# A change to a kernel

A Trainium2 kernel in raw Bass. Each change is traced through the code before it is run; then its result is given, and at the end why.

## The inputs

From the reference program:

~~~python
kernel_name = 'mk_gnn_preln_d2_gnn_r32_8db48f'
~~~

The reference program's inputs, by name, type and shape:

~~~text
x: float32 [625, 512]
src: int32 [10000]
dst: int32 [10000]
edge_type_3: int32 [10000]
node_type_3: int32 [625]
L0_gnn_W_rel: float32 [3, 512, 512]
L0_gnn_b_rel: float32 [3, 512]
L0_gnn_W_self: float32 [3, 512, 512]
L0_gnn_b_self: float32 [3, 512]
L1_gnn_W_qkv: float32 [1536, 512]
L1_gnn_b_qkv: float32 [1536]
L1_gnn_W_ff: float32 [512, 512]
L1_gnn_b_ff: float32 [512]
~~~

## The kernel

This version passes the check below. Parts that the changes do not touch are left out, as marked.

~~~python
from contextlib import ExitStack
import concourse.bass as bass
from concourse import mybir
F32 = mybir.dt.float32
F32R = mybir.dt.float32r
F16 = mybir.dt.float16
F8 = mybir.dt.float8e4
U32 = mybir.dt.uint32
I32 = mybir.dt.int32
ALU = mybir.AluOpType
ACT = mybir.ActivationFunctionType
AX = mybir.AxisListType
P = 128
BIG = 1.0e30
EPS = 1e-5
EXACT16 = 2048
def gnn_kernel(nc, x_d, src_d, dst_d, etype_d, ntype_d, wrel_d, brel_d, wself_d, bself_d,
               wqkv_d, bqkv_d, wff_d, bff_d, out_d):
    N, D = x_d.shape
    E = src_d.shape[0]
    R = wrel_d.shape[0]
    T = wself_d.shape[0]
    DK = 64
    H = D // DK
    KD = D // P
    NT = -(-N // P)
    NP = NT * P
    LAST = N - (NT - 1) * P
    EVEN = LAST // 16 * 16
    EL = 125
    EC = E // EL
# ... lines 32 to 38 stand in the diff
    SORTED = NT + T - 1
    SP = SORTED * P
    KEYS = NT * R * WIN
    SCALE = float(DK) ** -0.5
    BG = 32
    BROWS = 2 * BG + R + T
    NS, NPR = 3, 6
    assert (N, D, E, R, T) == (625, 512, 10000, 3, 3) and EC * EL == E
    with ExitStack() as ctx:
        def sb(name, shape, dt):
            return ctx.enter_context(nc.sbuf_tensor(name, shape, dt))
        def sem(name):
            return ctx.enter_context(nc.semaphore(name))
        xs = sb("xs", [P, NT, D], F32)
        ident = sb("ident", [P, P], F32)
        ident_r = sb("ident_r", [P, P], F32R)
        ident16 = sb("ident16", [P, P], F16)
        bhl = sb("bhl", [BROWS, D], F32R)
        bv_rows = sb("bv_rows", [P, D], F32)
        bff_rows = sb("bff_rows", [P, D], F32)
# ... lines 59 to 66 left out
        cnt6 = sb("cnt6", [BROWS, NP], F32R)
        bqkv_r = sb("bqkv_r", [3 * KD, P], F32)
        bqk = sb("bqk", [P, 2 * KD], F32)
# ... lines 70 to 77 left out
        place_u = sb("place_u", [P, NT], U32)
        stats = sb("stats", [P, NT, 6], F32)
        mv = sb("mv", [P, 2, NT, 2], F32)
# ... lines 81 to 89 left out
        Z_BYTES = 2 * KD * NP * 4
        W_BYTES = 2 * KD * D * 4
        RAW_BYTES = KD * D * 4
        ctx.enter_context(nc.sbuf_tensor("arena", [P, 167936 // 4], F32))
        arena0 = nc.sbuf_base - 167936
        def place(name, offset, shape, dt):
            return nc.alloc_sbuf_tensor_at(name, shape, dt, offset=arena0 + offset)
        o_z1, o_z0 = 0, Z_BYTES
        o_w = 2 * Z_BYTES
# ... lines 99 to 107 stand in the diff
        raw = [place(f"raw{i}", o_raw + i * RAW_BYTES, [P, KD, D], F32) for i in range(2)]
        h16 = place("h16", o_r4, [P, 2, NT, D], F16)
        adjT = place("adjT", o_r4 + 10240, [P, NT, R, NP], F16)
        adjT_res = place("adjT_res", o_r4 + 29440, [P, NT, R, NP], F8)
# ... lines 112 to 116 left out
        picked = place("picked", o_r4 + 55808, [P, 2, NW * G], F32)
        picked_row = place("picked_row", o_r4 + 61504, [P, NW * G], F16)
        pick = place("pick", o_r4 + 56768, [EC, NW, G], F32)
        pick_iota = place("pick_iota", o_r4 + 57248, [EC, NW, G], F32)
        tiles_i = place("tiles_i", o_r4 + 57728, [EC, 2, EL], I32)
        mcount = place("mcount", o_r4 + 39040, [P, 2, 512], F32)
        edges_f = place("edges_f", o_r4 + 58752, [EC, 3, EL], F32)
        below = place("below", o_r4 + 60256, [P, P], F32)
        ones = place("ones", o_r4 + 60768, [P, P], F32)
        bounds = place("bounds", o_r4 + 64000, [1, 3, 32], I32)
        bounds_f = place("bounds_f", o_r4 + 64384, [1, 4, 32], F32)
        tile_iota = place("tile_iota", o_r4 + 61280, [P, 8], F32)
        full = place("full", o_r4 + 61312, [P, NT], F32)
# ... lines 130 to 136 stand in the diff
        wqkvT = place("wqkvT", o_r4, [P, 2, KD, 3 * D], F32R)
        wffT = place("wffT", o_r4 + 49152, [P, 2, KD, D], F32R)
        q_st = place("q_st", o_z0, [P, H, NP], F32R)
# ... lines 140 to 149 left out
        sorted_d = nc.dram_tensor("sorted_rows", [SP, D], F32, kind="Internal").ap()
        self_d = nc.dram_tensor("self_rows", [SP, D], F32, kind="Internal").ap()
        norm_hl = place("norm_hl", o_r4 + 35328, [P, 2, H, DK], F32R)
        banks = ctx.enter_context(nc.psum_tensor("banks", [P, 8, 512], F32))
        s_fill = sem("s_fill")
# ... lines 155 to 157 left out
        s_x = sem("s_x")
        s_bias = sem("s_bias")
# ... lines 160 to 162 left out
        s_raw = [sem("s_raw0"), sem("s_raw1")]
        s_keys = sem("s_keys")
# ... lines 165 to 174 left out
        s_whole = sem("s_whole")
        s_adj = sem("s_adj")
        s_type = sem("s_type")
        s_place = sem("s_place")
# ... lines 179 to 187 stand in the diff
        s_factor = sem("s_factor")
        s_std = sem("s_std")
        s_y0 = sem("s_y0")
        s_y = sem("s_y")
        s_h16hi = sem("s_h16hi")
        s_whi = sem("s_whi")
        s_wlo = sem("s_wlo")
# ... lines 195 to 201 stand in the diff
        s_h16lo = sem("s_h16lo")
        s_mask = sem("s_mask")
# ... lines 204 to 222 left out
        s_xb = sem("s_xb")
        s_fin = sem("s_fin")
# ... lines 225 to 233 stand in the diff
            schedule += [("gemm", 1, it)] + wt_units[3 * it:3 * it + 3]
        schedule += [("wt", 3, 0), ("wt", 3, 1)]
        for it in range(NT):
# ... lines 237 to 240 left out
            if it == 0:
                schedule += [("wt", 3, 2), ("wt", 3, 3)]
# ... lines 243 to 260 stand in the diff
        def m_cols(part):
            return (0, 4 * P) if part == 0 else (4 * P, P)
# ... lines 263 to 271 left out
        for it in range(NT):
# ... lines 273 to 297 left out
        def _(sp):
# ... lines 299 to 301 left out
            sp.dma_start(xs[:, 0:NT - 1, :], x_d[0:(NT - 1) * P, :].rearrange("(t p) d -> p t d", p=P)
                         ).then_inc(s_x, 16)
            sp.dma_start(xs[0:EVEN, NT - 1, :], x_d[(NT - 1) * P:(NT - 1) * P + EVEN, :]).then_inc(s_x, 16)
            sp.dma_start(xs[EVEN:LAST, NT - 1, :], x_d[(NT - 1) * P + EVEN:N, :]).then_inc(s_x, 16)
            sp.wait_ge(s_x, 48)
# ... lines 307 to 327 stand in the diff
                elif q < R + 3:
                    w = wqkv_d[(q - R) * D:(q - R + 1) * D, :].rearrange("(k p) n -> p k n", p=P)
# ... lines 330 to 341 left out
        def _(pool):
# ... lines 343 to 356 left out
            nc.gpsimd.memset(picked[:], 0.0).then_inc(s_fill, 1)
            nc.gpsimd.iota(iota[:], [[1, KEYS]], base=1, channel_multiplier=0,
                           allow_small_or_imprecise_dtypes=True).then_inc(s_fill, 1)
            nc.gpsimd.memset(edge_keys[:], 0.0).then_inc(s_fill, 1)
# ... lines 361 to 367 stand in the diff
                           allow_small_or_imprecise_dtypes=True).then_inc(s_fill, 1)
            nc.gpsimd.iota(full[:], [[P, NT]], base=0, channel_multiplier=0,
                           allow_small_or_imprecise_dtypes=True).then_inc(s_fill, 1)
            pool.wait_ge(s_fill, 17)
# ... lines 372 to 374 left out
            nc.gpsimd.memset(sel6[:], 0.0).then_inc(s_fill, 1)
            nc.gpsimd.memset(mask6[:], 0.0).then_inc(s_fill, 1)
            nc.gpsimd.memset(eps_c[:], EPS).then_inc(s_fill, 1)
            pool.wait_ge(s_fill, 20)
# ... lines 379 to 385 stand in the diff
            pool.wait_ge(s_zero, 16)
            for it in range(NT):
                pool.wait_ge(s_y0, it + 1)
                nc.gpsimd.indirect_dma_start(sorted_d, bass.IndirectOffsetOnAxis(ap=place_u[:, it:it + 1], axis=0),
                                             in0[:, it, :], None).then_inc(s_scat, 16)
            for it in range(NT):
# ... lines 392 to 406 stand in the diff
                pool.wait_ge(s_ln, n + 1)
# ... lines 408 to 415 stand in the diff
                nc.gpsimd.tensor_tensor(xs[:, it, :], xs[:, it, :], bff_rows[:], ALU.add).then_inc(s_xb, 1)
            pool.wait_ge(s_xb, NT)
# ... lines 418 to 431 left out
        def _(act):
            act.dma_start(edges_i[:, 2, :], etype_d.rearrange("(c p) -> c p", p=EL)).then_inc(s_edges, 16)
            act.wait_ge(s_fill, 1)
            act.dma_start(ntype_i[0:NT - 1, :], ntype_d[0:(NT - 1) * P].rearrange("(t p) -> t p", p=P)
# ... lines 436 to 453 stand in the diff
                                     bias=eps_c[:]).then_inc(s_std, 1)
            def store_window(w):
                act.wait_ge(s_slot, G * (w + 1))
                nc.scalar.activation(adjT[:, :, :, w * WIN:(w + 1) * WIN],
                                     banks[:, w % 2, 0:NT * R * WIN].rearrange("p (t r i) -> p t r i", t=NT, r=R),
                                     ACT.Copy).then_inc(s_adj, 1)
            act.wait_ge(s_fill, FILLS)
# ... lines 461 to 480 stand in the diff
                    return
                act.wait_ge(s_unit, number[u] + 1)
                if kind == "h2T":
                    it = u[1]
                    ins = nc.scalar.activation(h2T[:, 0, :, it * P:(it + 1) * P],
# ... lines 486 to 496 stand in the diff
                    if u == ("wt", 0, 0):
                        act.wait_ge(s_mask, len(m_units))
                    to = wqkvT[:, 0, kt, g * D:(g + 1) * D] if g < 3 else wffT[:, 0, kt, :]
                    ins = nc.scalar.activation(to, bank(u), ACT.Copy)
                else:
                    _, a, half = u
# ... lines 503 to 512 left out
            def pipe_copy(u):
                kind, t = u
                act.wait_ge(s_pipe, pipe_no[u] + 1)
                if kind == "turn":
                    to = hsT[:, t % 4]
# ... lines 518 to 541 stand in the diff
                    if n_ln >= 2:
# ... lines 543 to 545 left out
                    n_ln += 1
# ... lines 547 to 554 stand in the diff
                                         scale=rstd[:, 1, it, 1:2]).then_inc(s_y, 1)
# ... lines 556 to 606 left out
        def _(dve):
            links = [0]
            def chain(ins):
                links[0] += 1
                ins.then_inc(s_chain, 1)
                dve.wait_ge(s_chain, links[0])
# ... lines 613 to 652 left out
            def window_bounds():
                dve.wait_ge(s_prep, 4)
                brow = banks[0:1, 3, 0:2 * NW]
                chain(nc.vector.tensor_copy(bounds_f[:, 0:2, 0:NW], brow.rearrange("p (b w) -> p b w", b=2)))
                chain(nc.vector.scalar_tensor_tensor(out=bounds_f[:, 2, 0:NW], in0=bounds_f[:, 0, 0:NW], scalar=1.0,
                                                     in1=bounds_f[:, 1, 0:NW], op0=ALU.add, op1=ALU.max))
                chain(nc.vector.tensor_tensor(bounds_f[:, 3, 0:NW], bounds_f[:, 2, 0:NW], bounds_f[:, 0, 0:NW],
                                              ALU.subtract))
                chain(nc.vector.tensor_reduce(bounds_f[:, 3, NW:NW + 1], bounds_f[:, 3, 0:NW], AX.X, ALU.max))
                nc.vector.tensor_copy(bounds[:, 2, 0:NW + 1], bounds_f[:, 3, 0:NW + 1]).then_inc(s_keys, 1)
                nc.vector.tensor_copy(bounds[:, 0, 0:NW], bounds_f[:, 0, 0:NW]).then_inc(s_keys, 1)
                nc.vector.tensor_copy(bounds[:, 1, 0:NW], bounds_f[:, 2, 0:NW]).then_inc(s_keys, 1)
            def chunk_keys():
                nc.vector.tensor_copy(edge_keys[0:EL, :, 0:EC], banks[0:EL, 2, 192:192 + 2 * EC]
                                      .rearrange("p (k c) -> p k c", k=2)).then_inc(s_keys, 1)
# ... lines 668 to 670 left out
            def type_masks():
                dve.wait_ge(s_prep, 5)
                for t in range(T):
                    nc.vector.tensor_scalar(type_mask[:, :, t], banks[:, 4, 400:400 + NT], float(t), None,
                                            ALU.is_equal).then_inc(s_type, 1)
# ... lines 676 to 688 left out
            def tile_types():
                chain(nc.vector.tensor_scalar(tile_off[:, 0, :], tile_iota[0:1, :], type_base[0:1, 1:2], None,
                                              ALU.is_ge))
                chain(nc.vector.scalar_tensor_tensor(out=tile_off[:, 1, :], in0=tile_iota[0:1, :],
                                                     scalar=type_base[0:1, 2:3], in1=tile_off[:, 0, :],
                                                     op0=ALU.is_ge, op1=ALU.add))
                nc.vector.tensor_scalar(tile_off_i[:], tile_off[:, 1, :], float(KD * D), None, ALU.mult
                                        ).then_inc(s_place, 1)
            def masks():
                dve.wait_ge(s_fill, FILLS)
                dve.wait_ge(s_type, 1 + T)
                for g in range(3):
                    nc.vector.tensor_copy(mask6[:, :, g * BG + R:g * BG + R + T], type_mask[:]
# ... lines 702 to 709 stand in the diff
                nc.vector.scalar_tensor_tensor(out=shift[:, layer, t0:t1], in0=mv[:, layer, t0:t1, 0], scalar=-1.0,
                                               in1=rstd[:, layer, t0:t1, 1], op0=ALU.mult, op1=ALU.mult
                                               ).then_inc(s_factor, 1)
# ... lines 713 to 717 left out
            def hot_group(w):
                par = w % 2
                if w >= 2:
                    dve.wait_ge(s_slot, G * (w - 1))
                nc.vector.tensor_tensor(row_hot[:, par], iota[:, 0:P].unsqueeze(1).broadcast_to([P, G, P]),
                                        picked_row[:, w * G:(w + 1) * G].unsqueeze(2).broadcast_to([P, G, P]),
                                        ALU.is_equal)
                for k in range(G):
                    n = w * G + k
                    key_one_hot(key_hot[:, par, k, :], picked[:, 1, n:n + 1], w).then_inc(s_hot, 1)
# ... lines 728 to 748 left out
            def unit_part(u):
# ... lines 750 to 760 left out
                elif kind == "cnt":
                    half = u[1]
                    cols = slice(half * HALF, (half + 1) * HALF)
                    lo_rows = slice(2 * BG, BROWS)
                    chain(nc.vector.tensor_copy(cnt6[:, cols], b[0:BROWS, 0:HALF]))
                    nc.vector.tensor_tensor(cnt6[lo_rows, cols], b[lo_rows, 0:HALF],
                                            cnt6[lo_rows, cols].bitcast(F32), ALU.subtract).then_inc(s_ufree, 1)
# ... lines 768 to 775 stand in the diff
                    to = (lambda part: wqkvT[:, part, kt, g * D:(g + 1) * D]) if g < 3 else \
                         (lambda part: wffT[:, part, kt, :])
                    nc.vector.tensor_tensor(to(1), b, to(0).bitcast(F32), ALU.subtract).then_inc(s_ufree, 1)
                elif kind == "m":
                    _, it, part = u
                    n = m_units.index(u)
                    c0, cn = m_cols(part)
# ... lines 783 to 824 left out
            dve.wait_ge(s_keys, PICKED)
# ... lines 826 to 858 stand in the diff
                    dve.wait_ge(s_bhi, 1)
# ... lines 860 to 865 stand in the diff
                    dve.wait_ge(s_self, 16 * NT)
# ... lines 867 to 869 left out
                    chain(nc.vector.scalar_tensor_tensor(out=xs[:, it, :], in0=self_sum[:, it, :], scalar=0.0,
                                                         in1=xs[:, it, :], op0=ALU.max, op1=ALU.add))
# ... lines 872 to 880 stand in the diff
                if kind == "smax":
# ... lines 882 to 931 left out
        def _(pe):
# ... lines 933 to 961 left out
            def first_chunks(w):
                if w >= 2:
                    pe.wait_ge(s_adj, w - 1)
                for k in range(G):
# ... lines 966 to 972 stand in the diff
               stop=True, skip_group_check=True)
# ... lines 974 to 978 left out
            def all_chunks():
                with pe.If(widest > G):
                    pe.wait_ge(s_adj, NW)
                    for w in range(NW):
# ... lines 983 to 985 left out
                        mm(banks[:, w % 2, 500:501], ident16[:], ident16[:, 0:1], start=True, stop=True,
                           skip_group_check=True)
                        with pe.Fori(0, count, F):
                            pe.wait_ge(s_further, pe.snap(filled, min_val=1, max_val=1 << 20))
                            pe.reg_add(filled, filled, F)
                            for k in range(F):
                                mm(banks[:, w % 2, 0:KEYS], further_row[:, k, :], further_key[:, k, :],
                                   start=False, stop=True, skip_group_check=True).then_inc(s_taken, 1)
                        mm(banks[:, w % 2, 500:501], ident16[:], ident16[:, 0:1], start=False, stop=True,
                           skip_group_check=True).then_inc(s_again, 1)
# ... lines 996 to 1018 stand in the diff
                kind = u[0]
# ... lines 1020 to 1027 left out
                elif kind == "cnt":
                    half = u[1]
                    cols = slice(half * HALF, (half + 1) * HALF)
# ... lines 1031 to 1035 left out
                    for it in range(NT):
                        a, z = max(it * P, half * HALF), min((it + 1) * P, (half + 1) * HALF)
                        if a < z:
                            mm(b[0:BROWS, a - half * HALF:z - half * HALF], mask6[:, it, :],
                               ident16[:, a - it * P:z - it * P], start=(a == half * HALF), stop=False,
                               skip_group_check=True)
# ... lines 1042 to 1046 left out
                    for r in range(R):
                        for jt in range(NT):
                            ins = mm(b[0:BROWS, 0:HALF], sel6[:, r, :], adjT[:, jt, r, cols], start=False,
                                     stop=(r == R - 1 and jt == NT - 1), skip_group_check=True)
# ... lines 1051 to 1057 stand in the diff
                    def add(adj, pick, start, stop):
                        for n, (p, jt) in enumerate(pick):
                            ins = mm(b[:, 0:HALF], h16[:, p, jt, feats], adj[:, jt, r, cols],
                                     start=(start and n == 0), stop=(stop and n == len(pick) - 1),
                                     skip_group_check=True)
                        return ins
# ... lines 1064 to 1071 left out
                    def add(adj, pick, start, stop):
                        for n, (r, jt) in enumerate(pick):
                            rows = (jt - tiles[0]) * P
                            ins = mm(b[:, rows:rows + P], adj[:, jt, r, it * P:(it + 1) * P], ident16[:],
                                     start=(start and n == 0), stop=(stop and n == len(pick) - 1),
                                     skip_group_check=True)
                        return ins
# ... lines 1079 to 1106 left out
            def gemm(to, lhs, it, weights, c0, cn, start=True):
                n = 0
                for kt in range(KD):
                    for pl, pw in PASSES:
                        ins = mm(to, lhs[:, pl, kt, it * P:(it + 1) * P], weights[:, pw, kt, c0:c0 + cn],
# ... lines 1112 to 1154 stand in the diff
                    it, h = divmod(n, H)
                    if n < H and n % 2 == 0:
# ... lines 1157 to 1243 left out
~~~

## The check

Each version is built for the chip and then run in the instruction-level simulator with its race detector on. The run must end, and the outputs must be finite and agree with the reference within bounds. A version can fail by a data race, a semaphore race, a deadlock, NaN or inf, wrong values, a read of memory that it has not written, or a refusal by the build. The simulator fills memory that was never written with NaN and refuses most reads of bytes that still belong to an earlier tile.

## Change 1, to the kernel above

~~~diff
--- before.py
+++ after.py
@@ -32,7 +32,6 @@
     WIN = 32
     NW = NP // WIN
     G, F = 6, 1
-    PIPE_FROM, PIPE_OVER = 8, 11
     HALF = NP // 2
     NK = N + N % 2
     KEY_COLS = (HALF, NK - HALF)
@@ -99,9 +98,13 @@
         o_raw = o_w + 2 * W_BYTES
         o_r4 = o_raw + 2 * RAW_BYTES + 2048
         o_ss = o_r4 + 4 * 4 * D * 2 * 4
-        hs = place("hs", o_z1, [P, SORTED, D], F32)
+        HS = 5
+        hs = place("hs", o_z1, [P, HS, D], F32)
+        y0 = [place("y0_hi", o_ss, [P, NT, D], F32R), place("y0_lo", o_z1 + 10240, [P, NT, D], F32R)]
         w_self = place("w_self", o_w, [P, T * KD * D], F32)
         hsT = place("hsT", o_w + T * KD * D * 4, [P, 4, KD, P], F32)
+        hT = [place("hT_hi", o_w + 16384, [P, KD, NP], F32R), place("hT_lo", o_z0 + 10240, [P, KD, NP], F32R)]
+        w0 = [place("w0_hi", o_raw + RAW_BYTES, [P, KD, D], F32R), place("w0_lo", o_raw, [P, KD, D], F32R)]
         zT = [place("zT_even", o_z0, [P, 2, KD, NP], F32R), place("zT_odd", o_z1, [P, 2, KD, NP], F32R)]
         h2T = place("h2T", o_z1, [P, 2, KD, NP], F32R)
         w_hl = [place(f"w_hl{i}", o_w + i * W_BYTES, [P, 2, KD, D], F32R) for i in range(2)]
@@ -130,7 +133,9 @@
         above = place("above", o_r4 + 61344, [P, T, NT], F32)
         place_f = place("place_f", o_r4 + 61408, [P, NT, T], F32)
         place_n = place("place_n", o_r4 + 61472, [P, NT], F32)
-        zero_rows = place("zero_rows", o_ss, [P, D], F32)
+        zero_fill = adjT_res[:].rearrange("p t r i -> p (t r i)").bitcast(F32)
+        adj32 = place("adj32", o_r4 + 39040, [P, NT, NP], F32R)
+        res32 = place("res32", o_r4 + 51840, [P, NT, P], F32R)
         mlog = place("mlog", o_r4 + 43136, [P, 2, 512], F32)
         self_sum = place("self_sum", o_ss, [P, NT, D], F32)
         in0 = place("in0", o_z0, [P, NT, D], F32)
@@ -179,9 +184,15 @@
         s_wself = [sem(f"s_wself{t}") for t in range(T)]
         s_zero = sem("s_zero")
         s_scat = sem("s_scat")
-        s_hs = [sem("s_hs0"), sem("s_hs1")]
+        s_hs = [sem(f"s_hs{i}") for i in range(5)]
         s_pipe = sem("s_pipe")
         s_pcopy = sem("s_pcopy")
+        s_plow = sem("s_plow")
+        s_w0hi = sem("s_w0hi")
+        s_w0lo = sem("s_w0lo")
+        s_conv = sem("s_conv")
+        s_res = sem("s_res")
+        s_agg = sem("s_agg")
         s_kept = sem("s_kept")
         s_self = sem("s_self")
         s_var = sem("s_var")
@@ -195,7 +206,6 @@
         s_unit = sem("s_unit")
         s_uhi = sem("s_uhi")
         s_ufree = sem("s_ufree")
-        s_gemm = sem("s_gemm")
         s_acc = sem("s_acc")
         s_mc = sem("s_mc")
         s_ln = sem("s_ln")
@@ -225,9 +235,9 @@
         s_out = [sem("s_out0"), sem("s_out1")]
         def z_units(r):
             return [("z", r, dt, half) for dt in range(KD) for half in range(2)]
-        schedule = [("cnt", 0, 0), ("cnt", 1, 0)] + z_units(0) + z_units(1)
+        schedule = [("cnt", 0, 0), ("cnt", 1, 0)] + z_units(1)
         for it in range(NT):
-            schedule += [("gemm", 0, it), ("m", it, 0), ("m", it, 1)]
+            schedule += [("agg", 0, it), ("m", it, 0), ("m", it, 1)]
         schedule += z_units(2)
         wt_units = [("wt", g, kt) for g in range(3) for kt in range(KD)]
         for it in range(NT):
@@ -243,18 +253,20 @@
         schedule += [("v", 0, 0), ("v", 1, 0), ("h2T", 3, 0), ("v", 2, 0), ("h2T", 4, 0), ("v", 3, 0), ("v", 4, 0)]
         schedule += [("k", a, half) for a in range(KD) for half in range(2)]
         schedule += [("q", a, half) for a in range(KD) for half in range(2)]
-        ring = [u for u in schedule if u[0] not in ("gemm", "sum", "ln")]
+        ring = [u for u in schedule if u[0] not in ("gemm", "agg", "sum", "ln")]
         number = {u: n for n, u in enumerate(ring)}
         def bank(u):
             return banks[:, 5 + number[u] % 3, :]
-        pipe_side = {w: [] for w in range(NW)}
-        pipe_side[PIPE_FROM] += [("turn", 0), ("turn", 1)]
+        front = [("hturn", 0), ("hturn", 1), ("y", 0), ("win", 0), ("hturn", 2), ("y", 1), ("hturn", 3), ("win", 1),
+                 ("hturn", 4), ("y", 2), ("win", 2), ("y", 3), ("win", 3), ("y", 4), ("win", 4), ("turn", 0), ("turn", 1)]
         for t in range(SORTED):
-            pipe_side[PIPE_FROM + t * PIPE_OVER // SORTED] += [("self", t)] + [("turn", t + 2)] * (t + 2 < SORTED)
-        pipe = [u for w in range(NW) for u in pipe_side[w]]
+            front += [("win", w) for w in range(5 + 2 * t, 7 + 2 * t if t < SORTED - 1 else NW)]
+            front += [("self", t)] + [("turn", t + 2)] * (t + 2 < SORTED)
+        pipe = [u for u in front if u[0] != "win"]
         pipe_no = {u: n for n, u in enumerate(pipe)}
+        low_done = {u: n + 1 for n, u in enumerate(u for u in pipe if u[0] in ("hturn", "y"))}
         def pipe_bank(u):
-            return banks[:, 2 + pipe_no[u] % 3, :]
+            return banks[:, 5 + pipe_no[u] % 3, :]
         act_units = [u for u in ring if u[0] in ("z", "wt", "h2T", "q", "k")]
         act_done = {u: n + 1 for n, u in enumerate(act_units)}
         m_units = [u for u in ring if u[0] == "m"]
@@ -307,21 +319,26 @@
             def self_weights(t):
                 sp.dma_start(w_self[:, t * KD * D:(t + 1) * KD * D].rearrange("p (k n) -> p k n", k=KD),
                              wself_d[t].rearrange("(k p) n -> p k n", p=P)).then_inc(s_wself[t], 16)
+            def sorted_rows(t):
+                sp.dma_start(hs[:, t % HS, :], sorted_d[t * P:(t + 1) * P, :]).then_inc(s_hs[t % HS], 16)
             self_weights(0)
             sp.wait_ge(s_scat, 16 * NT)
-            for half, (t0, t1) in enumerate(((0, 2), (2, SORTED))):
-                sp.dma_start(hs[:, t0:t1, :], sorted_d[t0 * P:t1 * P, :].rearrange("(t p) d -> p t d", p=P)
-                             ).then_inc(s_hs[half], 16)
+            for t in range(HS):
+                sorted_rows(t)
             self_weights(1)
+            sp.wait_ge(s_pipe, pipe_no[("y", NT - 1)] + 1)
             self_weights(2)
-            for q in range(R + 4):
-                if q == 2:
+            for q in range(1, R + 4):
+                if q == 3:
                     for t in range(SORTED):
                         sp.wait_ge(s_pcopy, pipe_no[("self", t)] + 1)
-                        sp.dma_start(self_d[t * P:(t + 1) * P, :], hs[:, t, :]).then_inc(s_kept, 16)
-                if q >= 2 and q - 2 < R:
-                    sp.wait_ge(s_wlo, KD * (q - 1))
-                elif q >= 2:
+                        sp.dma_start(self_d[t * P:(t + 1) * P, :], hs[:, t % HS, :]).then_inc(s_kept, 16)
+                        if t + HS < SORTED:
+                            sp.wait_ge(s_kept, 16 * (t + 1))
+                            sorted_rows(t + HS)
+                if 3 <= q < R + 2:
+                    sp.wait_ge(s_wlo, KD * (q - 2))
+                elif q >= R + 2:
                     sp.wait_ge(s_unit, number[("wt", q - 2 - R, KD - 1)] + 1)
                 if q < R:
                     w = wrel_d[q].rearrange("(k p) n -> p k n", p=P)
@@ -361,7 +378,7 @@
             pool.wait_ge(s_fill, 4)
             nc.gpsimd.tensor_copy(ident16[:], ident[:]).then_inc(s_fill, 1)
             nc.gpsimd.tensor_copy(ident_r[:], ident[:]).then_inc(s_ident, 1)
-            nc.gpsimd.memset(zero_rows[:], 0.0).then_inc(s_fill, 1)
+            nc.gpsimd.memset(zero_fill, 0.0).then_inc(s_fill, 1)
             nc.gpsimd.memset(ones[:], 1.0).then_inc(s_fill, 1)
             nc.gpsimd.memset(type_base[:], 0.0).then_inc(s_fill, 1)
             nc.gpsimd.iota(tile_iota[:], [[1, 8]], base=0, channel_multiplier=0,
@@ -379,7 +396,7 @@
             for r in range(R):
                 nc.gpsimd.memset(sel6[:, r, r:BROWS:BG], 1.0).then_inc(s_fill, 1)
             def weights_lo(q, kt):
-                pool.wait_ge(s_whi, q + 1)
+                pool.wait_ge(s_whi, q)
                 nc.gpsimd.tensor_tensor(w_hl[q % 2][:, 1, kt], raw[q % 2][:, kt],
                                         w_hl[q % 2][:, 0, kt].bitcast(F32), ALU.subtract).then_inc(s_wlo, 1)
             pool.wait_ge(s_place, 1)
@@ -392,15 +409,9 @@
                 pool.wait_ge(s_h16hi, it + 1)
                 nc.gpsimd.tensor_tensor(h16[:, 1, it, :], in0[:, it, :], h16[:, 0, it, :], ALU.subtract
                                         ).then_inc(s_h16lo, 1)
-            for kt in range(KD):
-                weights_lo(0, kt)
-            pool.wait_ge(s_kept, 16 * SORTED)
-            for it in range(NT):
-                nc.gpsimd.indirect_dma_start(self_sum[:, it, :], None, self_d,
-                                             bass.IndirectOffsetOnAxis(ap=place_u[:, it:it + 1], axis=0)
-                                             ).then_inc(s_self, 16)
-            for kt in range(KD):
-                weights_lo(1, kt)
+            for q in range(1, R):
+                for kt in range(KD):
+                    weights_lo(q, kt)
             for n, u in enumerate(m_units):
                 _, it, part = u
                 c0, cn = m_cols(part)
@@ -408,8 +419,12 @@
                 pool.wait_ge(s_ufree, number[u] + 1)
                 nc.gpsimd.tensor_tensor(mask_add[:, it, c0:c0 + cn], mask_add[:, it, c0:c0 + cn],
                                         mlog[:, n % 2, 0:cn], ALU.subtract).then_inc(s_mask, 1)
-            for kt in range(KD):
-                weights_lo(2, kt)
+            pool.wait_ge(s_kept, 16 * SORTED)
+            pool.wait_ge(s_agg, NT)
+            for it in range(NT):
+                nc.gpsimd.indirect_dma_start(self_sum[:, it, :], None, self_d,
+                                             bass.IndirectOffsetOnAxis(ap=place_u[:, it:it + 1], axis=0)
+                                             ).then_inc(s_self, 16)
             for it in range(NT):
                 pool.wait_ge(s_bias, BIASES_IN)
                 pool.wait_ge(s_y, it + 1)
@@ -436,18 +451,19 @@
                           ).then_inc(s_nodes, 16)
             act.dma_start(ntype_i[NT - 1:NT, 0:LAST], ntype_d[(NT - 1) * P:N].rearrange("(t p) -> t p", t=1)
                           ).then_inc(s_nodes, 16)
-            act.dma_start(bqkv_r[:], bqkv_d.rearrange("(o p) -> o p", p=P)).then_inc(s_bias, 16)
+            act.dma_start(raw[0][:], wrel_d[0].rearrange("(k p) n -> p k n", p=P)).then_inc(s_raw[0], 16)
             act.wait_ge(s_b0, 1)
             for g in range(3):
                 act.dma_start(b_raw[g * BG:g * BG + R, :], brel_d).then_inc(s_bias, 16)
                 act.dma_start(b_raw[g * BG + R:g * BG + R + T, :], bself_d).then_inc(s_bias, 16)
+            act.dma_start(bqkv_r[:], bqkv_d.rearrange("(o p) -> o p", p=P)).then_inc(s_bias, 16)
             def weights_hi(q):
                 act.wait_ge(s_raw[q % 2], 16 * (q // 2 + 1))
-                if q < 2:
-                    act.wait_ge(s_pipe, len(pipe))
-                else:
-                    act.wait_ge(s_gemm, q - 1)
+                act.wait_ge(s_pipe, len(pipe))
                 nc.scalar.activation(w_hl[q % 2][:, 0], raw[q % 2][:], ACT.Copy).then_inc(s_whi, 1)
+            def first_hi(kt):
+                act.wait_ge(s_raw[0], 16)
+                nc.scalar.activation(w0[0][:, kt], raw[0][:, kt], ACT.Copy).then_inc(s_w0hi, 1)
             def standard_deviation(layer, t0, t1, count):
                 act.wait_ge(s_var, count)
                 nc.scalar.activation(rstd[:, layer, t0:t1, 0], mv[:, layer, t0:t1, 1], ACT.Sqrt,
@@ -461,20 +477,22 @@
             nc.scalar.activation(warm[:, 0:1], eps_c[:], ACT.Sqrt)
             act.wait_ge(s_x, 48)
             act.dma_start(sorted_d.rearrange("(t p) d -> p t d", p=P),
-                          zero_rows[:].unsqueeze(1).broadcast_to([P, SORTED, D])).then_inc(s_zero, 16)
-            store_window(0)
-            standard_deviation(0, 0, NT, 1)
-            act.wait_ge(s_factor, 1)
+                          zero_fill[:, 0:D].unsqueeze(1).broadcast_to([P, SORTED, D])).then_inc(s_zero, 16)
             def rows0(it):
+                act.wait_ge(s_factor, 1 if it < 2 else 2)
                 nc.scalar.activation(in0[:, it, :], xs[:, it, :], ACT.Relu, bias=shift[:, 0, it:it + 1],
                                      scale=rstd[:, 0, it, 1:2]).then_inc(s_y0, 1)
             def h16_hi(it):
                 act.wait_ge(s_y0, it + 1)
                 nc.scalar.activation(h16[:, 0, it, :], in0[:, it, :], ACT.Copy).then_inc(s_h16hi, 1)
-            for it in range(NT):
-                rows0(it)
-            act.dma_start(bv_rows[:], bqkv_d[2 * D:3 * D].partition_broadcast(P)).then_inc(s_bias, 16)
-            act.dma_start(bff_rows[:], bff_d.partition_broadcast(P)).then_inc(s_bias, 16)
+            first_hi(0)
+            first_hi(1)
+            standard_deviation(0, 0, 2, 1)
+            first_hi(2)
+            rows0(0)
+            rows0(1)
+            first_hi(3)
+            standard_deviation(0, 2, NT, 2)
             def unit_part(u):
                 kind = u[0]
                 if kind not in ("z", "wt", "h2T", "q", "k"):
@@ -486,11 +504,12 @@
                                                bank(u).rearrange("p (k i) -> p k i", k=KD), ACT.Relu)
                 elif kind == "z":
                     _, r, dt, half = u
-                    if u == ("z", 0, 0, 0):
+                    if u == ("z", 1, 0, 0):
                         act.wait_ge(s_h16lo, NT)
-                    if u == ("z", 1, 0, 0):
+                    if u == ("z", 2, 0, 0):
                         act.wait_ge(s_kept, 16 * SORTED)
-                    ins = nc.scalar.activation(zT[r % 2][:, 0, dt, half * HALF:(half + 1) * HALF],
+                        act.wait_ge(s_agg, NT)
+                    ins = nc.scalar.activation(zT[(r + 1) % 2][:, 0, dt, half * HALF:(half + 1) * HALF],
                                                bank(u)[:, 0:HALF], ACT.Copy)
                 elif kind == "wt":
                     _, g, kt = u
@@ -518,24 +537,44 @@
                     if t >= 4:
                         act.wait_ge(s_pipe, pipe_no[("self", t - 4)] + 1)
                     ins = nc.scalar.activation(to, pipe_bank(u).rearrange("p (k i) -> p k i", k=KD), ACT.Copy)
+                elif kind == "hturn":
+                    ins = nc.scalar.activation(hT[0][:, :, t * P:(t + 1) * P],
+                                               pipe_bank(u).rearrange("p (k i) -> p k i", k=KD), ACT.Copy)
+                elif kind == "y":
+                    ins = nc.scalar.activation(y0[0][:, t, :], pipe_bank(u), ACT.Copy)
                 else:
-                    ins = nc.scalar.activation(hs[:, t, :], pipe_bank(u), ACT.Copy)
+                    ins = nc.scalar.activation(hs[:, t % HS, :], pipe_bank(u), ACT.Copy)
                 ins.then_inc(s_pcopy, 1)
-            for w in range(NW):
-                if w >= 1:
-                    for u in pipe_side[w - 1]:
-                        pipe_copy(u)
-                    store_window(w)
+            for u in front:
+                if u == ("y", 0):
+                    for it in range(2, NT):
+                        rows0(it)
+                if u[0] != "win":
+                    pipe_copy(u)
+                    continue
+                w = u[1]
+                store_window(w)
+                if w == 2:
+                    act.dma_start(bv_rows[:], bqkv_d[2 * D:3 * D].partition_broadcast(P)).then_inc(s_bias, 16)
+                    act.dma_start(bff_rows[:], bff_d.partition_broadcast(P)).then_inc(s_bias, 16)
                 if w == 4:
                     act.wait_ge(s_bias, BIASES_IN)
                     nc.scalar.activation(bhl[:], b_raw, ACT.Copy).then_inc(s_bhi, 1)
                 if 9 <= w < 9 + NT:
                     h16_hi(w - 9)
-            weights_hi(0)
+            weights_hi(1)
+            weights_hi(2)
             n_ln = 0
             for u in schedule:
-                if u in (("z", 1, 0, 0), ("z", 2, 0, 0)):
-                    weights_hi(u[1])
+                if u[0] == "agg":
+                    n = u[2]
+                    if n == 0:
+                        act.wait_ge(s_whole, 1)
+                    else:
+                        act.wait_ge(s_agg, n)
+                        act.wait_ge(s_res, n)
+                    nc.scalar.activation(res32[:], adjT_res[:, :, 0, n * P:(n + 1) * P], ACT.Copy).then_inc(s_res, 1)
+                    continue
                 if u[0] == "m":
                     cn = m_cols(u[2])[1]
                     act.wait_ge(s_mc, n_ln + 1)
@@ -547,8 +586,8 @@
                     continue
                 if u[0] == "ln":
                     it = u[1]
-                    standard_deviation(1, it, it + 1, 2 + it)
-                    act.wait_ge(s_factor, 2 + it)
+                    standard_deviation(1, it, it + 1, 3 + it)
+                    act.wait_ge(s_factor, 3 + it)
                     if it >= 2:
                         act.wait_ge(s_unit, number[("h2T", it - 2, 0)] + 1)
                     nc.scalar.activation(ybuf[:, it % 2, :], xs[:, it, :], ACT.Identity, bias=shift[:, 1, it:it + 1],
@@ -702,8 +741,8 @@
                                           ).then_inc(s_keys, 1)
             def biases():
                 dve.wait_ge(s_prep, 7)
-                nc.vector.tensor_copy(bqk[:, 0:KD], banks[:, 5, KD:2 * KD]).then_inc(s_keys, 1)
-                nc.vector.tensor_scalar(bqk[:, KD:2 * KD], banks[:, 5, 0:KD], -SCALE, None, ALU.mult
+                nc.vector.tensor_copy(bqk[:, 0:KD], banks[:, 2, 400 + KD:400 + 2 * KD]).then_inc(s_keys, 1)
+                nc.vector.tensor_scalar(bqk[:, KD:2 * KD], banks[:, 2, 400:400 + KD], -SCALE, None, ALU.mult
                                         ).then_inc(s_keys, 1)
             def factors(layer, t0, t1):
                 chain(nc.vector.reciprocal(rstd[:, layer, t0:t1, 1], rstd[:, layer, t0:t1, 0]))
@@ -768,8 +807,8 @@
                 elif kind == "z":
                     _, r, dt, half = u
                     cols = slice(half * HALF, (half + 1) * HALF)
-                    nc.vector.tensor_tensor(zT[r % 2][:, 1, dt, cols], b[:, 0:HALF],
-                                            zT[r % 2][:, 0, dt, cols].bitcast(F32), ALU.subtract
+                    nc.vector.tensor_tensor(zT[(r + 1) % 2][:, 1, dt, cols], b[:, 0:HALF],
+                                            zT[(r + 1) % 2][:, 0, dt, cols].bitcast(F32), ALU.subtract
                                             ).then_inc(s_ufree, 1)
                 elif kind == "wt":
                     _, g, kt = u
@@ -826,33 +865,68 @@
             dve.wait_ge(s_fill, 11)
             chain(nc.vector.tensor_scalar(picked_row[:], picked[:, 0, :], 1.0, None, ALU.add))
             node_types()
+            def statistics0(t0, t1):
+                for it in range(t0, t1):
+                    ins = nc.vector.bn_stats(stats[:, it, :], xs[:, it, :])
+                return ins
+            def moments0(t0, t1):
+                for it in range(t0, t1):
+                    ins = nc.vector.bn_aggr(mv[:, 0, it, :], stats[:, it, :])
+                ins.then_inc(s_var, 1)
+            def first_lo(kt):
+                dve.wait_ge(s_w0hi, kt + 1)
+                nc.vector.tensor_tensor(w0[1][:, kt], raw[0][:, kt], w0[0][:, kt].bitcast(F32), ALU.subtract
+                                        ).then_inc(s_w0lo, 1)
+            def pipe_low(u):
+                kind, it = u
+                dve.wait_ge(s_pcopy, pipe_no[u] + 1)
+                if kind == "hturn":
+                    cols = slice(it * P, (it + 1) * P)
+                    ins = nc.vector.tensor_tensor(hT[1][:, :, cols], pipe_bank(u).rearrange("p (k i) -> p k i", k=KD),
+                                                  hT[0][:, :, cols].bitcast(F32), ALU.subtract)
+                else:
+                    ins = nc.vector.tensor_tensor(y0[1][:, it, :], pipe_bank(u), y0[0][:, it, :].bitcast(F32),
+                                                  ALU.subtract)
+                ins.then_inc(s_plow, 1)
+            dve.wait_ge(s_x, 48)
+            chain(statistics0(0, 2))
+            moments0(0, 2)
+            type_masks()
+            statistics0(2, 3)
+            first_lo(0)
+            dve.wait_ge(s_std, 1)
+            factors(0, 0, 2)
+            for kt in range(1, KD):
+                first_lo(kt)
+            chain(statistics0(3, NT))
+            moments0(2, NT)
+            pipe_low(("hturn", 0))
+            dve.wait_ge(s_std, 2)
+            factors(0, 2, NT)
             hot_group(0)
-            type_masks()
-            dve.wait_ge(s_x, 48)
-            for it in range(NT):
-                ins = nc.vector.bn_stats(stats[:, it, :], xs[:, it, :])
-            chain(ins)
-            for it in range(NT):
-                ins = nc.vector.bn_aggr(mv[:, 0, it, :], stats[:, it, :])
-            ins.then_inc(s_var, 1)
+            pipe_low(("hturn", 1))
             dve.wait_ge(s_fill, FILLS)
             sorted_places()
-            dve.wait_ge(s_std, 1)
-            factors(0, 0, NT)
             hot_group(1)
-            tile_types()
-            window_bounds()
-            chunk_keys()
             asked = dve.alloc_register(name="asked_dve")
             dve.reg_mov(asked, F)
-            for w in range(NW):
+            for u in front[2:]:
+                if u[0] in ("hturn", "y"):
+                    pipe_low(u)
+                if u[0] != "win":
+                    continue
+                w = u[1]
+                if w < NW - 2:
+                    hot_group(w + 2)
                 if w == 3:
+                    tile_types()
+                    window_bounds()
+                    chunk_keys()
+                if w == 4:
+                    masks()
+                if w == 6:
                     dve.wait_ge(s_keys, EDGE_KEYS)
                     widest = dve.value_load(bounds[0:1, 2, NW:NW + 1], min_val=1, max_val=EC)
-                if w < NW - 2:
-                    hot_group(w + 2)
-                if w == 4:
-                    masks()
                 if w == 8:
                     biases()
                 if w == 10:
@@ -860,6 +934,8 @@
                     nc.vector.tensor_tensor(bhl[BG:BG + R + T, :], b_raw[BG:BG + R + T, :],
                                             bhl[BG:BG + R + T, :].bitcast(F32), ALU.subtract).then_inc(s_blo, 1)
             all_groups()
+            dve.wait_ge(s_adj, NW)
+            nc.vector.tensor_copy(adj32[:], adjT[:, :, 0, :]).then_inc(s_conv, 1)
             for u in schedule:
                 if u[0] == "sum":
                     it = u[1]
@@ -872,9 +948,9 @@
                     statistics(1, it).then_inc(s_var, 1)
                 elif u[0] == "ln":
                     it = u[1]
-                    dve.wait_ge(s_std, 2 + it)
+                    dve.wait_ge(s_std, 3 + it)
                     factors(1, it, it + 1)
-                elif u[0] != "gemm":
+                elif u[0] not in ("gemm", "agg"):
                     unit_part(u)
             for step in attention:
                 kind, n = step
@@ -966,7 +1042,6 @@
                     pe.wait_ge(s_hot, w * G + k + 1)
                     mm(banks[:, w % 2, 0:KEYS], row_hot[:, w % 2, k, :], key_hot[:, w % 2, k, :],
                        start=(k == 0), stop=True, skip_group_check=True).then_inc(s_slot, 1)
-            first_chunks(0)
             pe.wait_ge(s_type, 1 + T)
             pe.wait_ge(s_fill, FILLS)
             mm(banks[:, 4, 420:420 + NT * T], below[:], type_mask[:].rearrange("p n t -> p (n t)"), start=True,
@@ -996,23 +1071,43 @@
             def pipe_unit(u):
                 kind, t = u
                 n = pipe_no[u]
+                b = pipe_bank(u)
                 if n >= 3:
-                    pe.wait_ge(s_pcopy, n - 2)
-                if kind == "turn":
-                    pe.wait_ge(s_hs[0 if t < 2 else 1], 16)
+                    gone = pipe[n - 3]
+                    if gone in low_done:
+                        pe.wait_ge(s_plow, low_done[gone])
+                    else:
+                        pe.wait_ge(s_pcopy, n - 2)
+                if kind == "hturn":
+                    pe.wait_ge(s_y0, t + 1)
                     for kt in range(KD):
-                        ins = nc.tensor.transpose(pipe_bank(u)[:, kt * P:(kt + 1) * P], hs[:, t, kt * P:(kt + 1) * P],
+                        ins = nc.tensor.transpose(b[:, kt * P:(kt + 1) * P], in0[:, t, kt * P:(kt + 1) * P], ident[:])
+                elif kind == "y":
+                    pe.wait_ge(s_pcopy, pipe_no[("hturn", t)] + 1)
+                    for n, (pl, pw) in enumerate(PASSES):
+                        if pl == 1:
+                            pe.wait_ge(s_plow, low_done[("hturn", t)])
+                        for kt in range(KD):
+                            if t == 0 and n < 2:
+                                pe.wait_ge(s_w0lo if pw else s_w0hi, kt + 1)
+                            ins = mm(b, hT[pl][:, kt, t * P:(t + 1) * P], w0[pw][:, kt, :],
+                                     start=(n == 0 and kt == 0), stop=(n == 2 and kt == KD - 1))
+                elif kind == "turn":
+                    pe.wait_ge(s_hs[t % HS], 16 * (t // HS + 1))
+                    for kt in range(KD):
+                        ins = nc.tensor.transpose(b[:, kt * P:(kt + 1) * P], hs[:, t % HS, kt * P:(kt + 1) * P],
                                                   ident[:])
                 else:
                     pe.wait_ge(s_wself[min(t, T - 1)], 16)
                     pe.wait_ge(s_pcopy, pipe_no[("turn", t)] + 1)
                     for kt in range(KD):
-                        ins = mm(pipe_bank(u), hsT[:, t % 4, kt, :], w_self[:, bass.ds(offsets[t] + kt * D, D)],
+                        ins = mm(b, hsT[:, t % 4, kt, :], w_self[:, bass.ds(offsets[t] + kt * D, D)],
                                  start=(kt == 0), stop=(kt == KD - 1))
                 ins.then_inc(s_pipe, 1)
             def take_bank(u):
                 if number[u] == 0:
                     pe.wait_ge(s_keys, BIASES)
+                    pe.wait_ge(s_pcopy, len(pipe))
                 if number[u] >= 3:
                     pe.wait_ge(s_ufree, number[u] - 2)
             def unit(u):
@@ -1051,7 +1146,7 @@
                 elif kind == "z":
                     _, r, dt, half = u
                     cols = slice(half * HALF, (half + 1) * HALF)
-                    if (r, dt, half) == (0, 0, 0):
+                    if (r, dt, half) == (1, 0, 0):
                         pe.wait_ge(s_h16lo, NT)
                     feats = slice(dt * P, (dt + 1) * P)
                     pairs = [(p, jt) for jt in range(NT) for p in range(2)]
@@ -1112,43 +1207,60 @@
                                  start=(start and n == 0), stop=(n == 3 * KD - 1), skip_group_check=True)
                         n += 1
                 return ins
-            for w in range(NW):
-                if w:
-                    first_chunks(w)
-                if w == 2:
+            for u in front:
+                if u[0] != "win":
+                    pipe_unit(u)
+                    continue
+                w = u[1]
+                first_chunks(w)
+                if w == 4:
                     pe.wait_ge(s_keys, EDGE_KEYS)
                     pe.wait_ge(s_place, 2)
                     widest = pe.value_load(bounds[0:1, 2, NW:NW + 1], min_val=1, max_val=EC)
                     _, offsets = nc.values_load_multi_w_load_instructions(
                         tile_off_i[0:1, 0:SORTED], engines=(pe.engine,), min_val=0, max_val=(T - 1) * KD * D,
                         skip_runtime_bounds_check_because="the vector engine worked them out")
-                for u in pipe_side[w]:
-                    pipe_unit(u)
                 if w == 6:
                     pe.wait_ge(s_bias, BIASES_IN)
-                    nc.tensor.transpose(banks[:, 5, 0:3 * KD], bqkv_r[:], ident[0:3 * KD, 0:3 * KD]
+                    nc.tensor.transpose(banks[:, 2, 400:400 + 3 * KD], bqkv_r[:], ident[0:3 * KD, 0:3 * KD]
                                         ).then_inc(s_prep, 1)
+            def aggregate(it):
+                if it == 0:
+                    pe.wait_ge(s_conv, 1)
+                    pe.wait_ge(s_plow, len(low_done))
+                pairs = [(jt, p) for jt in range(NT) for p in range(2)]
+                def add(adj, c0, pick, start):
+                    for n, (jt, p) in enumerate(pick):
+                        ins = mm(banks[:, it, :], adj[:, jt, c0:c0 + P], y0[p][:, jt, :], start=(start and n == 0),
+                                 stop=False, skip_group_check=True)
+                    return ins
+                add(adj32, it * P, pairs[:-1], True)
+                with pe.If(widest > EXACT16 // EL):
+                    pe.wait_ge(s_res, it + 1)
+                    add(res32, 0, pairs, False)
+                add(adj32, it * P, pairs[-1:], False).then_inc(s_agg, 1)
             all_chunks()
             for u in schedule:
                 if u[0] in ("sum", "ln"):
+                    continue
+                if u[0] == "agg":
+                    aggregate(u[2])
                     continue
                 if u[0] != "gemm":
                     unit(u)
                     continue
                 _, r, it = u
                 if it == 0:
-                    pe.wait_ge(s_wlo, KD * (r + 1))
+                    pe.wait_ge(s_wlo, KD * r)
                     pe.wait_ge(s_ufree, number[("z", r, KD - 1, 1)] + 1)
-                if r == 0:
+                if r == 1:
                     if it == 0:
                         pe.wait_ge(s_blo, 1)
-                    mm(banks[:, it, :], cnt6[:, it * P:(it + 1) * P], bhl[:], start=True, stop=False,
+                    mm(banks[:, it, :], cnt6[:, it * P:(it + 1) * P], bhl[:], start=False, stop=False,
                        skip_group_check=True)
-                ins = gemm(banks[:, it, :], zT[r % 2], it, w_hl[r % 2], 0, D, start=False)
+                ins = gemm(banks[:, it, :], zT[(r + 1) % 2], it, w_hl[r % 2], 0, D, start=False)
                 if r == R - 1:
                     ins.then_inc(s_acc, 1)
-                elif it == NT - 1:
-                    ins.then_inc(s_gemm, 1)
             for step in attention:
                 kind, n = step
                 if kind == "score":
~~~

### Trace

1. Diff, hunk by hunk.
 - PIPE_FROM/PIPE_OVER are removed.
 - Placements: hs shrinks to 5 slots. New names are y0_hi/lo, hT_hi/lo, w0_hi/lo, zero_fill (a view of adjT_res), adj32 and res32.
 - Semaphores: five s_hs, plus s_plow, s_w0hi, s_w0lo, s_conv, s_res, s_agg. s_gemm is gone.
 - Schedule: z_units(0) is gone and ("agg", 0, it) replaces gemm 0. `front` drives windows and pipe, and pipe banks become 5 to 7.
 - SP: slot-wise sorted rows; weights start at q=1.
 - Pool: zero_fill memset, weights_lo for q=1 and 2, gather moved behind the masks and s_agg.
 - ACT: raw[0] load, first_hi, split layer-0 deviation, pipe copies, res32 copies.
 - DVE: biases read bank 2, split statistics, first_lo, pipe_low, adj32 copy.
 - PE: hturn/y units, aggregate into banks 0 to 4, gemm parity change.

2. Byte map from the arena base. Z_BYTES = 20480, W_BYTES = 16384, RAW_BYTES = 8192. z1 is 0..20480, z0 20480..40960, o_w 40960..73728, o_raw 73728..90112, o_r4 92160, o_ss 157696, end 167936. y0_hi takes 5*512*4 = 10240 and ends exactly at 167936. hs is 0..10240 and y0_lo 10240..20480. in0 is 20480..30720 and hT_lo 30720..40960. The arena does not grow.

3. Does hT_hi (57344..67584) collide with w_self type 2 (57344..65536) or hsT slot 0 (65536..67584)? Type 2 is loaded behind `sp.wait_ge(s_pipe, pipe_no[("y", NT - 1)] + 1)`. The slot 0 copy follows PE's turn 0, issued after y 4, and its s_pipe increment. TensorE matmuls complete in program order, so both are closed.

4. w0_lo lies on raw[0], and first_lo subtracts in place, element on element. ACT's first_hi(kt) reads raw[0][:, kt] before incrementing s_w0hi, for which first_lo(kt) waits. SP reloads raw[1] (w0_hi) at q=1 and raw[0] at q=2, both behind y 4. weights_hi(2) waits for s_raw[0] >= 32, which is the two loads. Closed.

5. hs slots: t=5 enters slot 0 after `sp.wait_ge(s_kept, 16 * (t + 1))` with t=0, and t=6 enters slot 1 after 32. PE's turn 5 waits for s_hs[0] >= 32. SP has no earlier wait that needs turn 5, since q=1 and q=2 load freely. No cycle.

6. Front start-up. DVE gives s_var 1; ACT has done first_hi(0), first_hi(1) and then the deviation; DVE's first_lo(0) needs only s_w0hi 1, then s_std 1, then factors give s_factor 1. rows0(0) and rows0(1) proceed. DVE's moments0(2, NT) gives s_var 2, and ACT reaches that deviation after first_hi(3). PE hturn 0 needs s_y0 1, ACT copies, and DVE pipe_low follows. rows0(2..4) sit before ACT's y 0 copy and need s_factor 2, which DVE gives without y 0. Window 0 then has hot_group(0). No cycle shows in printed lines; PE's lines 974-978 are left out.

7. Pipe banks: unit n waits for s_plow of `gone` if it was hturn or y, otherwise s_pcopy n-2. The first ring unit waits for `s_pcopy, len(pipe)`, and the y units precede the last self units, so the low readers are done too. bqkv's transpose goes to bank 2 columns 400..411 after EDGE_KEYS, and agg 2 writes bank 2 only after BIASES. Closed.

8. zT parity: r=1 uses zT[0] over in0 and hT_lo. The s_h16lo wait of 5 covers in0, and the pipe being over covers hT_lo. r=2 uses zT[1] over hs and y0_lo, behind s_kept and s_agg 5. self_sum over y0_hi is gathered behind `pool.wait_ge(s_agg, NT)`. Closed.

9. zero_fill: 9600 bytes give 2400 words, so `0:D` fits. The memset covers all of adjT_res, so ACT's res32 copy reads written bytes even when no residue is stored.

10. adj32: offset o_r4+39040, size 5*640*4 = 12800, up to 51840. res32 runs 51840..54400, below picked at 55808. Which other names live there? `mcount = place("mcount", o_r4 + 39040, [P, 2, 512], F32)` takes 39040..43136 and mlog takes 43136..47232. Both lie inside adj32. Tile jt=0 of adj32 is 39040..41600, jt=1 ends at 44160, jt=2 at 46720, jt=3 at 49280.

11. Are they in use while adj32 is live? The schedule runs agg 0, m(0,0), m(0,1), agg 1, m(1,0) and so on. adj32 is written once by DVE, before its schedule loop. aggregate(1) on PE reads `adj[:, jt, c0:c0 + P]` with c0=128, jt=0: bytes 39552..40064. That is inside mcount slot 0 (39040..41088). After the m(0,0) matmuls, DVE's m part feeds `act.wait_ge(s_mc, n_ln + 1)`, and ACT produces mlog, which Pool subtracts as `mlog[:, n % 2, 0:cn]`. The exact store lines are left out, but Pool's printed read of mlog needs ACT's write there between agg units.

12. Does any wait hold those stores until agg 4 is done? s_agg is new, and its waits are all in the diff: Pool's gather, ACT's ("z", 2, 0, 0), and ACT's agg n waiting for n. ACT's wait at agg 1 is for s_agg 1 only, so the m(0,*) stores precede or run beside agg 1. DVE skips agg wholly through `elif u[0] not in ("gemm", "agg")`. PE does not wait for DVE's m(0,0) before agg 1 either; take_bank only looks three units back. So PE's reads of adj32 in agg 1 are unordered with DVE's mcount write and ACT's mlog write at m(0,0).

13. The effect on values: counts and logarithms would replace adjacency entries for later aggregations, wrong even with a fortunate order. The race exists on every schedule and sits at the first overlapping access.

14. Remaining places: gemm r=1 starts with start=False onto agg sums, whose first matmul had start=True per bank, fine. s_wlo KD*r is 4 for r=1, matching weights_lo(1).

15. Weighing: steps 3 to 9 close. The overlap of adj32 with mcount and mlog is certain from printed offsets and the printed schedule. The race detector should report the unordered pair before the output comparison. The forecast is a data race, with wrong values as the second possibility.

Verdict before the run: it fails with a data race (chance of passing: 6 in 100).

### Result

The version read memory that it had not written, or went out of bounds.

~~~text
RuntimeError: Attempt to read data for sbuf tensor adj32_89 (id: 84) accessed memory that's potentially conflicting with
  - mlog_91 (line 95, 
~~~

## Why change 1 failed

Another version passed the same check. Against the failing version:

~~~diff
--- before.py
+++ after.py
@@ -122,7 +122,7 @@
         pick = place("pick", o_r4 + 56768, [EC, NW, G], F32)
         pick_iota = place("pick_iota", o_r4 + 57248, [EC, NW, G], F32)
         tiles_i = place("tiles_i", o_r4 + 57728, [EC, 2, EL], I32)
-        mcount = place("mcount", o_r4 + 39040, [P, 2, 512], F32)
+        mcount = place("mcount", o_r4 + 54400, [P, 2, 512], F32)
         edges_f = place("edges_f", o_r4 + 58752, [EC, 3, EL], F32)
         below = place("below", o_r4 + 60256, [P, P], F32)
         ones = place("ones", o_r4 + 60768, [P, P], F32)
@@ -136,7 +136,7 @@
         zero_fill = adjT_res[:].rearrange("p t r i -> p (t r i)").bitcast(F32)
         adj32 = place("adj32", o_r4 + 39040, [P, NT, NP], F32R)
         res32 = place("res32", o_r4 + 51840, [P, NT, P], F32R)
-        mlog = place("mlog", o_r4 + 43136, [P, 2, 512], F32)
+        mlog = place("mlog", o_r4 + 58496, [P, 2, 512], F32)
         self_sum = place("self_sum", o_ss, [P, NT, D], F32)
         in0 = place("in0", o_z0, [P, NT, D], F32)
         wqkvT = place("wqkvT", o_r4, [P, 2, KD, 3 * D], F32R)
~~~

The message reports a read of `adj32` over bytes that now belong to `mlog`. The change places `adj32` at `o_r4 + 39040` with 5 * 640 * 4 = 12800 bytes, so it ends at 51840. The kept `mlog` at `o_r4 + 43136` takes 4096 bytes to 47232, and `mcount` at 39040 takes 39040 to 43136; both lie inside it.

DVE fills `adj32` once, before its schedule loop. The schedule then interleaves `("agg", 0, it), ("m", it, 0), ("m", it, 1)`, so mask units write the log and count buffers between aggregations, while PE still has `adj[:, jt, c0:c0 + P]` to read. The checker refuses the read by PE because the bytes had passed to `mlog`. Which aggregation met it first is not shown; a later one than agg 0 is likely. The deciding rule, one live owner per byte, comes from the message and the printed offsets.

The repair moves `mcount` to 54400..58496 and `mlog` to 58496..62592, beyond `res32`, which ends at 54400. That separates the buffers, a cure for this overlap. A chip would be harmed: logarithms and counts replace adjacency entries. The chip was not run.

The trace in hindsight. Steps 10 to 13 found the overlap, but step 15 gave the wrong class: "The race detector should report the unordered pair before the output comparison". It weighed only a race against wrong values. It never tested the ownership rule in the check's own text, that the simulator "refuses most reads of bytes that still belong to an earlier tile". `adj32`, `mcount` and `mlog` are separate names from `place`, written in turn and then read under the older name. Step 13's "wrong even with a fortunate order" already describes such a read, which the check's text lists as a failure of its own.

Step 12 stops at "unordered". The stale read remains even if every access is ordered as the schedule is written, with the mask units between the aggregations, so missing waits were not the deciding property. Step 13's "The race exists on every schedule" is also stronger than the shown waits support, since the store lines are left out.

Step 9 calls the `zero_fill` rows 2400 words, which is right: 5 * 3 * 640 = 9600 bytes. The other sums recount correctly.

To carry over. When a new buffer is placed by offset over older named ones, list every name in its byte range and every write between its fill and its last read; if another name is written there first, forecast a read of another tile's data, and weigh a data race too where the two accesses are also unordered.
